# A change to a kernel

A Trainium2 kernel in raw Bass. Each change is traced through the code before it is run; then its result is given, and at the end why.

## The inputs

From the reference program:

~~~python
kernel_name = 'mk_lm_tower_d1_tok_ids1024_r4_413bc0'
~~~

The reference program's inputs, by name, type and shape:

~~~text
x: int32 [8, 512]
L0_tok_embed_table: float32 [500, 256]
L0_tok_conv_w: float32 [256, 1, 31]
L0_tok_conv_b: float32 [256]
L0_attn_w_qkv: float32 [256, 3072]
L0_attn_w_out: float32 [1024, 256]
L0_attn_b_out: float32 [256]
L0_ffn_router_w: float32 [8, 256]
L0_ffn_w1: float32 [256, 3072]
L0_ffn_w2: float32 [3072, 256]
~~~

## The kernel

This version passes the check below. Parts that the changes do not touch are left out, as marked.

~~~python
from contextlib import ExitStack
from dataclasses import dataclass
from typing import Callable
import concourse.bass as bass
from concourse import mybir
F32 = mybir.dt.float32
F32R = mybir.dt.float32r
BF16 = mybir.dt.bfloat16
I32 = mybir.dt.int32
U32 = mybir.dt.uint32
ALU = mybir.AluOpType
ACT = mybir.ActivationFunctionType
AX = mybir.AxisListType.X
P = 128
BATCHES, SEQ, DIM = 8, 512, 256
# ... lines 16 to 18 left out
HEADS, DH = 16, 64
INNER = HEADS * DH
SCALE = DH ** -0.5
EPS = 1e-5
BLK = 32
CG = P // BLK
NBLK = SEQ // BLK
GROUPS = DIM // CG
SETS = GROUPS // 4
WIN = 2 * BLK
PITCH = 64
KC = DIM // P
TT = SEQ // P
PAIRS = INNER // P
# ... lines 33 to 35 left out
PICKED = 14
# ... lines 37 to 43 left out
FC = MAXW // P
TOPK = 2
QROWS = TOKENS + P
FILLER_ROW = EXPERTS * QROWS
# ... lines 48 to 65 left out
class Batch:
    def __init__(self, n, par, half):
        self.n, self.par, self.half = n, par, half
    def nth(self, per, k):
        return self.n * per + k
    def is_first(self, count):
        return self.n < count
# ... lines 73 to 90 left out
class DownWeights:
# ... lines 92 to 94 left out
    def high(self, act, n):
        act.wait_ge(self.raw_in[n], 16)
        for src, dst in piece(self.store, n, self.hi):
            last = act.activation(dst, src, ACT.Copy)
        last.then_inc(self.hi_ready, 1)
    def low(self, dve, n, nth):
        dve.wait_ge(self.hi_ready, nth)
        for (src, hi), (_, dst) in zip(piece(self.store, n, self.hi), piece(self.store, n, self.lo)):
            last = dve.tensor_tensor(dst, src, hi.bitcast(F32), ALU.subtract)
# ... lines 104 to 116 left out
def tower(nc, x, embeddings, conv_w, conv_b, w_qkv, w_out, b_out, router_w, w1, w2, out):
    top = ExitStack()
    with top:
        bank = [top.enter_context(nc.psum_tensor(f"bank{i}", [P, 512], F32)) for i in range(8)]
# ... lines 121 to 124 left out
        taps_d = nc.dram_tensor("taps_d", [DIM + 1, PITCH], F32).ap()
# ... lines 126 to 142 left out
        with ExitStack() as attn_ctx:
            wv_t = sbuf(attn_ctx, "wv_t", [P, PAIRS, DIM])
            wo = sbuf(attn_ctx, "wo", [P, PAIRS, DIM])
# ... lines 146 to 180 left out
def convolve(nc, ctx, sem, bank, ident, x, embeddings, conv_w, conv_b, w_qkv, w_out, b_out,
# ... lines 182 to 222 left out
    def load_windows(eng, q):
        width = 16 * PITCH
        src = bass.AP(taps_d.tensor, 16 * q * PITCH, [[1, BLK], [GROUPS * PITCH, CG], [1, width]])
        eng.dma_start(windows[:, 16 * q:16 * q + 16, :].rearrange("p g w -> p (g w)"), src
# ... lines 227 to 229 left out
    def by_rows(src, dst):
        parts = [(src[:, 0:INNER], dst[:, 0:INNER])]
        for r in range(2):
            parts.append((src[:, INNER:].rearrange("p (j r x d) -> p r j x d", r=2, x=2, d=DH)[:, r],
                          dst[:, INNER:].rearrange("p (j x r d) -> p r j x d", r=2, x=2, d=DH)[:, r]))
        return parts
    with nc.Block() as block:
        @block.sync
        def _(sp):
# ... lines 239 to 255 left out
            for r in range(2):
                for c in range(2):
                    sp.dma_start(wo[DH * r:DH * r + DH, c::2],
                                 w_out.rearrange("(j r c e) n -> r c e j n", r=2, c=2, e=DH)[r, c]
# ... lines 260 to 267 left out
        def _(pool):
# ... lines 269 to 279 left out
            for k in range(KC):
                pool.wait_ge(wqk_hi_ready, k + 1)
                for (src, high), (_, low) in zip(by_rows(wqk[:, k], wqk_hi[:, k]), by_rows(wqk[:, k], wqk_lo[:, k])):
                    last = nc.gpsimd.tensor_tensor(low, src, high.bitcast(F32), ALU.subtract)
                last.then_inc(wqk_lo_ready, 1)
        @block.scalar
        def _(act):
# ... lines 287 to 303 left out
            def take_picked(pair):
                act.wait_ge(picked_psum, pair + 1)
                at = PICKED - 2 - 2 * pair
                nc.scalar.activation(rows[:, at:at + 2, :], bank[pair][:].rearrange("p (n c) -> p n c", n=2),
# ... lines 308 to 325 left out
            for k in range(KC):
                for src, high in by_rows(wqk[:, k], wqk_hi[:, k]):
                    last = nc.scalar.activation(high, src, ACT.Copy)
# ... lines 329 to 332 left out
        def _(dve):
# ... lines 334 to 340 left out
            nc.vector.tensor_reduce(same_ch[:], ident[:].rearrange("p (i c) -> p c i", c=CG), AX, ALU.add
                                    ).then_inc(masks_ready, 1)
            nc.vector.tensor_reduce(tail_rows[:], ident[:, P - CG * PAD:P], AX, ALU.add).then_inc(masks_ready, 1)
            nc.vector.tensor_reduce(head_rows[:], ident[:, 0:P - CG * PAD], AX, ALU.add).then_inc(masks_ready, 1)
# ... lines 345 to 358 left out
            def take_turned(s):
                dve.wait_ge(rows_turned, s + 1)
                src = bank[s % 4][:].rearrange("p (g s b) -> p g s b", g=4, s=NBLK)
                dst = turned[:, s % 4]
                nc.vector.tensor_copy(dst[:, :, 1:NBLK], src[:, :, 1:NBLK])
                nc.vector.tensor_scalar(dst[:, :, 0], src[:, :, 0], head_rows[:, 0:1], None, ALU.mult)
                nc.vector.tensor_scalar(dst[:, :, NBLK], src[:, :, 0], tail_rows[:, 0:1], None, ALU.mult
                                        ).then_inc(turned_ready, 1)
            def add_bias(s):
# ... lines 368 to 370 left out
                src = bank[4 + s % 4][:].rearrange("p (g c o) -> p g c o", g=4, c=CG)
                dst = h[:].rearrange("p o (c g) -> p g c o", c=CG)[:, 4 * s:4 * s + 4]
                bias = cb_all[:].rearrange("p (c g) -> p g c", c=CG)[:, 4 * s:4 * s + 4].unsqueeze(3
                    ).to_broadcast([P, 4, CG, BLK])
                nc.vector.tensor_tensor(dst, src, bias, ALU.add).then_inc(conv_added, 1)
# ... lines 376 to 399 left out
        def _(pe):
            def turn(s):
# ... lines 402 to 464 left out
            turn(0)
            turn(1)
            for s in range(SETS):
                if s + 2 < SETS:
                    turn(s + 2)
# ... lines 470 to 494 left out
def attend(nc, ctx, sem, bank, ident, base, base0, rw_t, w1, w2, h_d, store, h_in, loaded, h_stored, raw_in,
# ... lines 496 to 507 left out
    k_negmax = sbuf("k_negmax", [P, PAIRS])
    k_exps = sbuf("k_exps", [P, 2, SEQ])
    k_sum = sbuf("k_sum", [P, 2, PAIRS])
    k_inv = sbuf("k_inv", [P, PAIRS])
    k = sbuf("k", [P, TT, INNER])
    context = sbuf("context", [P, PAIRS, DH])
    g = sbuf("g", [P, PAIRS, DIM])
# ... lines 515 to 533 left out
    which = sbuf("which", [P, TOPK * TT, EXPERTS])
    counted = sbuf("counted", [P, TT * EXPERTS], BF16)
    place = sbuf("place", [P, TT, EXPERTS])
    placed = sbuf("placed", [P, TOPK * TT, EXPERTS])
    slotf = sbuf("slotf", [P, TOPK * TT])
    slot = sbuf("slot", [P, TOPK * TT], U32)
    before = sbuf("before", [P, P], BF16)
    every = sbuf("every", [P, P], BF16)
    expert_no = sbuf("expert_no", [P, EXPERTS])
    token_no = sbuf("token_no", [P, TT])
    row_last = k[:].rearrange("p t n -> p (t n)")[:, TT * INNER - TT * TOPK * ROW:].rearrange(
        "p (t c n) -> p t c n", t=TT, c=TOPK)
    def row_of(b):
        return row_last if b.is_last() else row[:]
    stored = [sem(f"stored{i}") for i in range(2)]
    consts_pool = sem("consts_pool")
    ln_chain, stats_ready, var_ready, rstd_ready, xn_ready = (
        sem(n) for n in ("ln_chain", "stats_ready", "var_ready", "rstd_ready", "xn_ready"))
    res_ready, qk_psum, xt_hi_ready, xt_lo_ready, q_chain = (
        sem(n) for n in ("res_ready", "qk_psum", "xt_hi_ready", "xt_lo_ready", "q_chain"))
    q_shifted, q_exp_ready, q_inv_ready, q_ready, k_max_ready = (
        sem(n) for n in ("q_shifted", "q_exp_ready", "q_inv_ready", "q_ready", "k_max_ready"))
    m_first_psum, m_first_hi, m_first_lo = (sem(n) for n in ("m_first_psum", "m_first_hi", "m_first_lo"))
    k_exp_ready, k_psum, k_ready, tail_chain, tail_psum = (
        sem(n) for n in ("k_exp_ready", "k_psum", "k_ready", "tail_chain", "tail_psum"))
    ctx_ready, g_ready, m_hi_ready, m_lo_ready, res_added = (
        sem(n) for n in ("ctx_ready", "g_ready", "m_hi_ready", "m_lo_ready", "res_added"))
    stats2_ready, var2_ready, rstd2_ready, row_ready, x2t_ready = (
        sem(n) for n in ("stats2_ready", "var2_ready", "rstd2_ready", "row_ready", "x2t_ready"))
    prob_exp_ready, counted_ready, rank_psum, slots_ready, queued = (
        sem(n) for n in ("prob_exp_ready", "counted_ready", "rank_psum", "slots_ready", "queued"))
    route_chain, logits_psum, logits_ready, dve_passed, pool_passed, pe_passed = (
# ... lines 566 to 571 stand in the diff
        return bank[3 + c % 2]
    def tail_bank(use):
        return bank[5 + use % 3]
    def g_bank(b, n):
        return bank[n] if b.is_last() else tail_bank(2 + n)
    def m_bank(b, kk):
        return bank[4 + kk][:, 0:DIM] if b.is_last() else tail_bank(6)[:, DIM * kk:DIM * kk + DIM]
    def last_sum(t):
        return bank[(6, 0, 1, 2)[t]][:, 0:DIM]
    def x2_bank(b, kk):
        return bank[4 + kk] if b.is_last() else tail_bank(9 + kk)
    def route_bank(b):
        return bank[3] if b.is_last() else tail_bank(11)
    def steps(engine, step):
        batches = [Batch(n, n % 2, n // 2) for n in range(BATCHES)]
        def at(n):
            return batches[n] if 0 <= n < BATCHES else None
        for n in range(-1, BATCHES):
            step(at(n), at(n - 1), at(n + 1), at(n - 2))
        return batches[-1], batches[-2]
    def sync(sp):
        @unless_none
        def load(b):
            if b.is_first(2):
                if b.n == 1:
                    for later in range(2, BATCHES):
                        store_h(sp, h_d, store, later).then_inc(h_stored, 16)
                return
            sp.wait_ge(xn_ready, b.nth(1, -1))
            sp.wait_ge(res_ready, b.nth(1, -1))
            if b.is_first(3):
                sp.wait_ge(h_stored, 16 * (BATCHES - 2))
# ... lines 604 to 607 left out
            if b.is_first(3) and b.n == 2:
# ... lines 609 to 622 left out
        def step(b, prev, nxt, old):
            load(nxt)
# ... lines 625 to 629 left out
    def gpsimd(pool):
# ... lines 631 to 660 left out
        def residual(b):
            pool.wait_ge(loaded[b.par], (b.half + 1) * 16)
            if not (b.is_first(2)):
                pool.wait_ge(stored[b.par], b.half * 16)
                pool.wait_ge(row_ready, b.nth(1, -1))
            elif b.n == 0:
# ... lines 667 to 670 left out
        def root(b, mv, ve, r, ready, mid, done):
# ... lines 672 to 674 left out
            nc.gpsimd.tensor_tensor(r[:], ve[:], minus_half[:], ALU.pow).then_inc(done, 1)
        @unless_none
        def root1(b):
            root(b, mean_var, var_eps, rstd, stats_ready, var_ready, rstd_ready)
        @unless_none
        def root2(b):
            root(b, mean_var2, var_eps2, rstd2, stats2_ready, var2_ready, rstd2_ready)
        @unless_none
        def q_norm(b, u):
            pool.wait_ge(q_inv_ready, b.nth(Q_UNITS, u + 1))
            v = q[:, b.par, u // 2, 512 * (u % 2):512 * (u % 2) + 512].rearrange("p (h d) -> p h d", d=DH)
            nc.gpsimd.tensor_tensor(v, v, q_inv[:, b.par, u].unsqueeze(2).to_broadcast([P, 8, DH]), ALU.mult
                                    ).then_inc(q_ready, 1)
        @unless_none
        def enqueue(b, first=0, upto=TOPK * TT):
            if first == 0:
                wait_apart(pool, slots_ready, b.nth(1, 1), pool_passed)
            for c in range(TOPK):
                for t in range(max(first - TT * c, 0), min(upto - TT * c, TT)):
                    pool.indirect_dma_start(
                        out=queue_d, in_=row_of(b)[:, t, c, :], in_offset=None,
                        out_offset=bass.IndirectOffsetOnAxis(ap=slot[:, TT * c + t:TT * c + t + 1], axis=0)
                    ).then_inc(queued, 16)
        @unless_none
        def w1_pads(last):
            pool.wait_ge(qk_psum, BATCHES * QK_USES)
            pool.wait_ge(tail_psum, last.nth(TAIL_USES, 2))
            for kk in range(KC):
                for part in range(2):
                    pad = w1_parts[kk][:, part].bitcast(F32)[:, WIDE * MAXW:]
                    nc.gpsimd.memset(pad.rearrange("p (e w) -> p e w", w=MAXW)[:, :, NARROW_W:MAXW], 0.0
                                     ).then_inc(w1_zero, 1)
        def step(b, prev, nxt, old):
            enqueue(old)
            q_norm(b, 0)
            q_norm(b, 1)
            q_norm(b, 2)
            q_norm(b, 3)
            q_norm(b, 4)
            q_norm(b, 5)
            q_norm(b, 6)
            q_norm(b, 7)
            root1(nxt)
            root2(prev)
            residual(nxt)
        last, ahead = steps(pool, step)
        w1_pads(last)
        enqueue(ahead, 0, 6)
        root2(last)
        enqueue(ahead, 6)
        enqueue(last)
    def scalar(act):
        def copy(dst, src, waits, done):
            for s, v in waits:
                act.wait_ge(s, v)
            nc.scalar.activation(dst, src, ACT.Copy).then_inc(done, 1)
        @unless_none
        def xt_high(b, kk):
            copy(xt_hi[:, b.par, kk], qk_bank(kk)[:], [(qk_psum, b.nth(QK_USES, kk + 1))], xt_hi_ready)
        @unless_none
        def q_exps(b, u):
            act.wait_ge(q_shifted, b.nth(Q_UNITS, u + 1))
            v = q[:, b.par, u // 2, 512 * (u % 2):512 * (u % 2) + 512]
            nc.scalar.activation(v, v, ACT.Exp, scale=SCALE).then_inc(q_exp_ready, 1)
        @unless_none
        def k_exp(b, c):
# ... lines 741 to 747 stand in the diff
            copy(k[:, :, P * c:P * c + P], k_bank(c)[:].rearrange("p (t e) -> p t e", t=TT),
                 [(k_psum, b.nth(PAIRS, c + 1))], k_ready)
        @unless_none
        def g_take(b, n):
            copy(g[:, 4 * (n // 2) + n % 2:4 * (n // 2) + 4:2], g_bank(b, n)[:].rearrange("p (a n) -> p a n", a=2),
                 [(tail_psum, b.nth(TAIL_USES, 3 + n))], g_ready)
        @unless_none
        def m_high(b):
            copy(m_hi[:], tail_bank(6)[:].rearrange("p (a n) -> p a n", a=2),
                 [(tail_psum, b.nth(TAIL_USES, 7))], m_hi_ready)
        def m_high_of(last, kk):
            waits, done = ((m_first_psum, 1), m_first_hi) if kk == 0 else ((tail_psum, last.nth(TAIL_USES, 7)), m_hi_ready)
            copy(m_hi[:, kk], m_bank(last, kk), [waits], done)
        @unless_none
        def x2_take(b, kk):
            copy(x2_t[:, kk], x2_bank(b, kk)[:], [(tail_psum, b.nth(TAIL_USES, 10 + kk))], x2t_ready)
        @unless_none
        def logits_take(b):
            copy(logits_t, route_bank(b)[:, 2 * P:3 * P], [(logits_psum, b.nth(1, 1))], logits_ready)
        @unless_none
        def prob_exp(b):
            act.wait_ge(tail_psum, b.nth(TAIL_USES, 12))
            logits = route_bank(b)[:, 0:P].rearrange("p (t e) -> p t e", t=TT)[:, :, 0:EXPERTS]
            nc.scalar.activation(prob[:], logits, ACT.Exp, scale=-1.0).then_inc(prob_exp_ready, 1)
        @unless_none
        def w1_high(last, kk):
            act.wait_ge(raw_in[kk], 16)
            act.wait_ge(qk_psum, BATCHES * QK_USES)
            if kk == 1:
                act.wait_ge(tail_psum, last.nth(TAIL_USES, 2))
# ... lines 778 to 784 stand in the diff
            q_exps(b, 2)
            g_take(prev, 0)
            g_take(prev, 1)
            q_exps(b, 3)
            g_take(prev, 2)
            g_take(prev, 3)
            q_exps(b, 4)
            q_exps(b, 5)
            q_exps(b, 6)
            q_exps(b, 7)
            k_exp(b, 0)
            m_high(prev)
            k_exp(b, 1)
            k_take(b, 0)
            k_exp(b, 2)
            k_exp(b, 3)
            k_take(b, 1)
            k_exp(b, 4)
            k_take(b, 2)
            k_exp(b, 5)
            k_take(b, 3)
            x2_take(prev, 0)
            x2_take(prev, 1)
            k_exp(b, 6)
            k_take(b, 4)
            xt_high(nxt, 0)
            xt_high(nxt, 1)
            k_exp(b, 7)
            k_take(b, 5)
            logits_take(prev)
            k_take(b, 6)
            k_take(b, 7)
# ... lines 817 to 829 left out
        logits_take(last)
        prob_exp(last)
    def vector(dve):
        dve.wait_ge(consts_pool, 9)
        def link(ins, chain, b, per, n, apart=False):
            ins.then_inc(chain, 1)
            if apart:
                wait_apart(dve, chain, b.nth(per, n), dve_passed)
            else:
                dve.wait_ge(chain, b.nth(per, n))
        @unless_none
        def ln_stats(b):
            dve.wait_ge(loaded[b.par], (b.half + 1) * 16)
            for t in range(TT):
                last = nc.vector.bn_stats(stats[:, t], h_in[:, b.par, t])
            link(last, ln_chain, b, LN_LINKS, 1, apart=True)
            for t in range(TT):
                last = nc.vector.bn_aggr(mean_var[:, t], stats[:, t])
            last.then_inc(stats_ready, 1)
        @unless_none
        def ln_apply(b):
            dve.wait_ge(rstd_ready, b.nth(1, 1))
            if not (b.is_first(1)):
                dve.wait_ge(qk_psum, b.nth(QK_USES, 2 - QK_USES))
            for t in range(TT):
                last = nc.vector.tensor_scalar(xn[:, t], h_in[:, b.par, t], mean_var[:, t, 0:1], rstd[:, t:t + 1],
                                               ALU.subtract, ALU.mult)
            last.then_inc(xn_ready, 1)
        @unless_none
        def xt_low(b, kk):
            dve.wait_ge(xt_hi_ready, b.nth(KC, kk + 1))
            nc.vector.tensor_tensor(xt_lo[:, b.par, kk], qk_bank(kk)[:], xt_hi[:, b.par, kk].bitcast(F32),
# ... lines 862 to 869 stand in the diff
            nc.vector.tensor_tensor(v, src, q_max[:, u % 2].unsqueeze(2).to_broadcast([P, 8, DH]), ALU.subtract
                                    ).then_inc(q_shifted, 1)
        @unless_none
        def q_total(b, u):
            dve.wait_ge(q_exp_ready, b.nth(Q_UNITS, u + 1))
            v = q[:, b.par, u // 2, 512 * (u % 2):512 * (u % 2) + 512].rearrange("p (h d) -> p h d", d=DH)
            link(nc.vector.tensor_reduce(q_sum[:, u % 2], v, AX, ALU.add), q_chain, b, Q_LINKS,
                 min(2 * u + 3, Q_LINKS))
# ... lines 878 to 887 stand in the diff
            if n == 0:
                dve.wait_ge(k_exp_ready, b.nth(PAIRS, PAIRS))
                link(nc.vector.reciprocal(k_inv[:], k_sum[:, b.par]), tail_chain, b, TAIL_LINKS, 1)
            dve.wait_ge(tail_psum, b.nth(TAIL_USES, n + 1))
            nc.vector.tensor_tensor(context[:, 4 * n:4 * n + 4],
                                    tail_bank(n)[:, 0:4 * DH].rearrange("p (a d) -> p a d", a=4),
                                    k_inv[:, 4 * n:4 * n + 4].unsqueeze(2).to_broadcast([P, 4, DH]), ALU.mult
                                    ).then_inc(ctx_ready, 1)
        @unless_none
        def m_low(b):
            dve.wait_ge(m_hi_ready, b.nth(1, 1))
            nc.vector.tensor_tensor(m_lo[:], tail_bank(6)[:].rearrange("p (a n) -> p a n", a=2),
                                    m_hi[:].bitcast(F32), ALU.subtract).then_inc(m_lo_ready, 1)
        def m_low_of(last, kk):
            if kk == 0:
                dve.wait_ge(m_first_hi, 1)
            else:
                dve.wait_ge(m_hi_ready, last.nth(1, 1))
            nc.vector.tensor_tensor(m_lo[:, kk], m_bank(last, kk), m_hi[:, kk].bitcast(F32), ALU.subtract
                                    ).then_inc(m_lo_ready if kk else m_first_lo, 1)
        def add_half(b, n):
            dve.wait_ge(tail_psum, b.nth(TAIL_USES, 8 + n))
            r = res[:, b.par, 2 * n:2 * n + 2]
            if b.is_last():
                nc.vector.tensor_tensor(r[:, 0], last_sum(2 * n), r[:, 0], ALU.add)
                last = nc.vector.tensor_tensor(r[:, 1], last_sum(2 * n + 1), r[:, 1], ALU.add)
            else:
                last = nc.vector.tensor_tensor(r, tail_bank(7 + n)[:].rearrange("p (t c) -> p t c", t=2), r, ALU.add)
            last.then_inc(res_added, 1)
        def stats_half(b, n):
            dve.wait_ge(res_added, b.nth(2, n + 1))
# ... lines 919 to 943 left out
        def ln2_apply(b):
            dve.wait_ge(rstd2_ready, b.nth(1, 1))
            if not (b.is_first(1) or b.is_last()):
# ... lines 947 to 976 left out
        def route_slots(b):
# ... lines 978 to 982 left out
                then(nc.vector.tensor_tensor(top_sum[:], best[:, :, 0], best[:, :, 1], ALU.add))
                then(nc.vector.tensor_scalar(top_sum[:], top_sum[:], 1e-20, None, ALU.add))
                then(nc.vector.reciprocal(top_sum[:], top_sum[:]))
                nc.vector.tensor_tensor(row_of(b)[:, :, :, DIM], best[:, :, 0:TOPK],
                                        top_sum[:].unsqueeze(2).to_broadcast([P, TT, TOPK]), ALU.mult)
                then(nc.vector.tensor_copy(row_of(b).bitcast(I32)[:, :, :, DIM + 1],
                                           token_no[:].unsqueeze(2).to_broadcast([P, TT, TOPK])))
                then(nc.vector.tensor_scalar(token_no[:], token_no[:], float(SEQ), None, ALU.add))
            def next_base():
                then(nc.vector.tensor_tensor(base[:], rank[:, TT], base[:], ALU.add))
            rank = route_bank(b)[:, P:P + (TT + 1) * EXPERTS].rearrange("p (t e) -> p t e", e=EXPERTS)
            if b.is_last():
                gates()
            dve.wait_ge(rank_psum, b.nth(1, 1))
            then(nc.vector.tensor_tensor(place[:], rank[:, 0:TT], base[:].unsqueeze(1).to_broadcast(
                [P, TT, EXPERTS]), ALU.add))
            if not b.is_last():
                next_base()
                gates()
            for c in range(TOPK):
                last = nc.vector.tensor_tensor(placed[:, TT * c:TT * c + TT], which[:, TT * c:TT * c + TT],
                                               place[:], ALU.mult)
            then(last)
            then(nc.vector.tensor_reduce(slotf[:], placed[:], AX, ALU.add))
            if b.is_last():
                dve.wait_ge(queued, b.nth(16 * TOPK * TT, 0))
            nc.vector.tensor_copy(slot[:], slotf[:]).then_inc(slots_ready, 1)
            if b.is_last():
                next_base()
            assert n[0] == ROUTE_LINKS, n[0]
        def w1_low(kk, part):
# ... lines 1014 to 1020 stand in the diff
            q_total(b, 0)
            q_shift(b, 2)
            q_total(b, 1)
            context_take(prev, 0)
            context_take(prev, 1)
            route_slots(old)
            q_shift(b, 3)
            q_total(b, 2)
            q_shift(b, 4)
            q_total(b, 3)
            q_shift(b, 5)
            q_total(b, 4)
            q_shift(b, 6)
            q_total(b, 5)
            q_shift(b, 7)
            q_total(b, 6)
            q_total(b, 7)
            k_max(b, 0)
            ln_stats(nxt)
            m_low(prev)
            k_max(b, 1)
            add_attention(prev)
            ln2_stats(prev)
            k_max(b, 2)
            k_max(b, 3)
            ln2_apply(prev)
            k_max(b, 4)
            k_max(b, 5)
            ln_apply(nxt)
            k_max(b, 6)
            k_max(b, 7)
            xt_low(nxt, 0)
            xt_low(nxt, 1)
# ... lines 1054 to 1075 left out
        space, at = x2_t[:].rearrange("p k n -> p (k n)"), [0]
        def taken(rows, n):
            at[0] += n
            return space[0:rows, at[0] - n:at[0]]
# ... lines 1080 to 1090 left out
        chained(nc.vector.tensor_copy(table.tiles[:], table.count_i[:]))
        dve.wait_ge(table.consts, 4)
        chained(nc.vector.tensor_tensor(upto_tiles, table.upto[:], table.tiles[:].unsqueeze(1).to_broadcast(
            [P, EXPERTS, EXPERTS]), ALU.mult))
        chained(nc.vector.tensor_reduce(table.end[:], upto_tiles, AX, ALU.add))
        full = [1, TABLE, EXPERTS]
        chained(nc.vector.tensor_tensor(passed, table.end[0:1].unsqueeze(1).to_broadcast(full),
                                     table.tile_no[:].unsqueeze(2).to_broadcast(full), ALU.is_le))
        chained(nc.vector.tensor_reduce(expert_f, passed, AX, ALU.add))
        chained(nc.vector.tensor_tensor(passed, passed, table.tiles[0:1].unsqueeze(1).to_broadcast(full),
                                        ALU.mult))
        chained(nc.vector.tensor_reduce(start_f, passed, AX, ALU.add))
        chained(nc.vector.tensor_tensor(start_f, table.tile_no[:], start_f, ALU.subtract))
        chained(nc.vector.tensor_scalar(start_f, start_f, float(P), None, ALU.mult))
        chained(nc.vector.scalar_tensor_tensor(out=start_f, in0=expert_f, scalar=float(QROWS), in1=start_f,
                                            op0=ALU.mult, op1=ALU.add))
        chained(nc.vector.tensor_copy(table.row_of[:], start_f))
        chained(nc.vector.memset(differs[:, 0:1], 0.0))
        chained(nc.vector.tensor_tensor(differs[:, 1:], expert_f[:, 1:], expert_f[:, 0:TABLE - 1], ALU.not_equal))
        chained(nc.vector.tensor_scalar(table.apart[:], differs, 16.0, None, ALU.mult))
        chained(nc.vector.tensor_scalar(expert_f, expert_f, float(EXPERTS - 1), None, ALU.min))
        pairs = expert_f.rearrange("p (n u) -> p n u", u=2)
        chained(nc.vector.scalar_tensor_tensor(out=word2, in0=pairs[:, :, 1], scalar=float(EXPERTS),
                                               in1=pairs[:, :, 0], op0=ALU.mult, op1=ALU.add))
        pairs = word2.rearrange("p (n u) -> p n u", u=2)
        chained(nc.vector.scalar_tensor_tensor(out=word4, in0=pairs[:, :, 1], scalar=float(EXPERTS ** 2),
                                               in1=pairs[:, :, 0], op0=ALU.mult, op1=ALU.add))
        pairs = word4.rearrange("p (n u) -> p n u", u=2)
        nc.vector.scalar_tensor_tensor(out=table.word_of[:], in0=pairs[:, :, 1], scalar=float(EXPERTS ** 4),
                                       in1=pairs[:, :, 0], op0=ALU.mult, op1=ALU.add).then_inc(table.ready, 1)
    def tensor(pe):
        pe.wait_ge(consts_pool, 9)
# ... lines 1123 to 1139 stand in the diff
                      (route_chain, ROUTE_LINKS, BEST_LINKS + 2)]
        def tail_free(b, use):
            prev = use - 3
            if prev < 0 and first(b):
                return
            done, per, n = TAIL_READS[prev % TAIL_USES]
            pe.wait_ge(done, b.nth(per, n if prev >= 0 else n - per))
        @unless_none
        def xt(b, kk):
            pe.wait_ge(xn_ready, b.nth(1, 1))
            qk_free(b, kk)
            for t in range(TT):
                last = nc.tensor.transpose(qk_bank(kk)[:, P * t:P * t + P], xn[:, t, P * kk:P * kk + P], ident[:])
            last.then_inc(qk_psum, 1)
        def split_product(o, pairs):
            n = 0
            for lh, ll, rh, rl in pairs:
                for a, c in ((lh, rh), (lh, rl), (ll, rh)):
                    n += 1
                    last = nc.tensor.matmul(o, a, c, start=(n == 1), stop=(n == 3 * len(pairs)))
            return last
        @unless_none
        def q_unit(b, u):
# ... lines 1163 to 1179 stand in the diff
        def k_turn(b, c):
            pe.wait_ge(k_exp_ready, b.nth(PAIRS, c + 1))
            if c >= 2 or not first(b):
                pe.wait_ge(k_ready, b.nth(PAIRS, c - 1))
            for t in range(TT):
                last = nc.tensor.transpose(k_bank(c)[:, P * t:P * t + P], k_exps[:, c % 2, P * t:P * t + P],
                                           ident[:])
            last.then_inc(k_psum, 1)
        @unless_none
        def context_of(b, n):
            pe.wait_ge(q_ready, b.nth(Q_UNITS, Q_UNITS))
            pe.wait_ge(k_ready, b.nth(PAIRS, PAIRS))
            tail_free(b, n)
            for a in range(4):
                for t in range(TT):
                    for r in range(2):
                        c, d = P * (4 * n + a) + DH * r, DH * head_at(4 * n + a, r)
                        last = nc.tensor.matmul(
                            tail_bank(n)[DH * r:DH * r + DH, DH * a:DH * a + DH], k[:, t, c:c + DH],
                            q[:, b.par, t, d:d + DH], start=(t == 0), stop=(t == TT - 1),
                            tile_position=(0, DH * r))
            last.then_inc(tail_psum, 1)
        @unless_none
        def g_of(b, n):
            pe.wait_ge(ctx_ready, b.nth(2, n + 1))
            if not b.is_last():
                tail_free(b, 2 + 2 * n)
                tail_free(b, 3 + 2 * n)
            pe.sem_inc(pe_passed, 1)
            for i in range(2):
                for x in range(2):
                    for r in range(2):
                        a = 4 * n + 2 * i + x
                        last = nc.tensor.matmul(
                            g_bank(b, 2 * n + r)[DH * x:DH * x + DH, DIM * i:DIM * i + DIM],
                            context[DH * r:DH * r + DH, a], wo[DH * r:DH * r + DH, a], start=True, stop=True,
                            tile_position=(DH * r, DH * x))
            last.then_inc(tail_psum, 2)
        @unless_none
        def m_of(b):
            pe.wait_ge(g_ready, b.nth(4, 4))
            tail_free(b, 6)
            for kk in range(KC):
                for a in range(PAIRS):
                    last = nc.tensor.matmul(tail_bank(6)[:, DIM * kk:DIM * kk + DIM],
                                            wv_t[:, a, P * kk:P * kk + P], g[:, a],
                                            start=(a == 0), stop=(a == PAIRS - 1))
            last.then_inc(tail_psum, 1)
        def m_of_last(b):
            for first in range(0, PAIRS, 4):
                pe.wait_ge(g_ready, b.nth(4, first // 2 + 2))
                for kk in range(KC):
                    for a in range(first, first + 4):
                        last = nc.tensor.matmul(m_bank(b, kk), wv_t[:, a, P * kk:P * kk + P], g[:, a],
                                                start=(a == 0), stop=(a == PAIRS - 1))
# ... lines 1235 to 1255 left out
        def attention_of(b):
            pe.wait_ge(m_hi_ready, b.nth(1, 1))
            pe.wait_ge(m_lo_ready, b.nth(1, 1))
            for n in range(2):
                tail_free(b, 7 + n)
                for a in range(2):
                    t = P * (2 * n + a)
                    last = split_product(tail_bank(7 + n)[:, DIM * a:DIM * a + DIM], [
# ... lines 1264 to 1266 left out
        @unless_none
        def x2_turn(b):
            pe.wait_ge(row_ready, b.nth(1, 1))
            for kk in range(KC):
                if not b.is_last():
                    tail_free(b, 9 + kk)
                for t in range(TT):
                    last = nc.tensor.transpose(x2_bank(b, kk)[:, P * t:P * t + P],
                                               row_of(b)[:, t, 0, P * kk:P * kk + P], ident[:])
                last.then_inc(tail_psum, 1)
        @unless_none
        def router(b):
            pe.wait_ge(x2t_ready, b.nth(KC, KC))
            if not b.is_last():
                tail_free(b, 11)
            for kk in range(KC):
                for t in range(TT):
                    last = nc.tensor.matmul(route_bank(b)[COLS * t:COLS * t + COLS, 2 * P:3 * P], rw_t[:, kk],
                                            x2_t[:, kk, P * t:P * t + P], start=(kk == 0), stop=(kk == KC - 1),
                                            tile_position=(0, COLS * t))
            last.then_inc(logits_psum, 1)
        @unless_none
        def router_turn(b):
            pe.wait_ge(logits_ready, b.nth(1, 1))
            nc.tensor.transpose(route_bank(b)[:, 0:P], logits_t, ident[:]).then_inc(tail_psum, 1)
        @unless_none
        def ranks(b):
            pe.wait_ge(counted_ready, b.nth(1, 1))
            for t in range(TT + 1):
                o = route_bank(b)[:, P + EXPERTS * t:P + EXPERTS * t + EXPERTS]
                terms = [(every, s) for s in range(t)] + [(before, t)] * (t < TT)
                for n, (a, s) in enumerate(terms):
# ... lines 1299 to 1305 stand in the diff
            q_unit(b, 1)
            q_unit(b, 2)
            context_of(prev, 0)
            ranks(old)
            context_of(prev, 1)
            q_unit(b, 3)
            q_unit(b, 4)
            g_of(prev, 0)
            q_unit(b, 5)
            g_of(prev, 1)
            q_unit(b, 6)
            q_unit(b, 7)
            k_unit(b, 0)
            m_of(prev)
            k_unit(b, 1)
            k_turn(b, 0)
            attention_of(prev)
            k_unit(b, 2)
            k_turn(b, 1)
            k_unit(b, 3)
            k_unit(b, 4)
            k_turn(b, 2)
            k_unit(b, 5)
            k_turn(b, 3)
            x2_turn(prev)
            k_unit(b, 6)
            k_turn(b, 4)
            k_unit(b, 7)
            xt(nxt, 0)
            xt(nxt, 1)
            k_turn(b, 5)
            router(prev)
            k_turn(b, 6)
        last, ahead = steps(pe, step)
        k_turn(last, 7)
# ... lines 1341 to 1353 left out
def experts(nc, ctx, sem, bank, ident, store, table, queue_d, out, w1_parts, w1_lo_ready, w1_zero, w2_split, queued,
# ... lines 1355 to 1377 left out
    def adds_before(turn, u):
        return turn * (SLOTS // RING) + u // RING
# ... lines 1380 to 1398 left out
    def sync(sp):
# ... lines 1400 to 1403 left out
        def load(j, at):
            if j >= SLOTS:
                sp.wait_ge(row_used, j - SLOTS + 1)
            sp.dma_start(rows[:, j % SLOTS], queue_d[bass.ds(at, P), :]).then_inc(rows_in[j % SLOTS], 16)
# ... lines 1408 to 1440 left out
    def scalar(act):
# ... lines 1442 to 1455 left out
        def take_y(turn, u):
            need(act, down_done, turn * SLOTS + u + 1)
            need(act, added[u % RING], adds_before(turn, u) * 16)
            nc.scalar.activation(y[:, u % RING], bank[6 + u % 2][:, 0:DIM], ACT.Copy).then_inc(y_ready, 1)
        def step(words, turn, u, width):
            j = turn * SLOTS + u
# ... lines 1462 to 1467 left out
            if 2 <= j <= TILES + 1:
                take_y(turn, u - 2)
# ... lines 1470 to 1472 left out
        for e in range(EXPERTS):
            at = act.value_load(table.end_i[0:1, e:e + 1], min_val=0, max_val=FILLER_ROW)
            act.dma_start(queue_d[bass.ds(at, P), :], table.filler[:]).then_inc(table.filled, 16)
# ... lines 1476 to 1479 left out
    def vector(dve):
# ... lines 1481 to 1484 left out
        def take_token(turn, u):
            need(dve, added[u % RING], adds_before(turn - 1, u + RING) * 16)
# ... lines 1487 to 1498 left out
        def step(words, turn, u, width):
            j = turn * SLOTS + u
            if j < TILES:
                square(j, u, width)
                take_token(turn, u)
# ... lines 1504 to 1513 left out
    def tensor(pe):
        def x_turn(j, u, slot, turn):
            need(pe, rows_in[slot], (turn + 1) * 16)
# ... lines 1517 to 1521 left out
        def split_product(o, pairs, parts):
            n = 0
            for lh, ll, rh, rl in pairs:
                for a, c in ((lh, rh), (lh, rl), (ll, rh)):
                    n += 1
                    last = nc.tensor.matmul(o, a, c, start=(n == 1), stop=(n == parts))
            return last
        def up(j, u, e, width):
# ... lines 1530 to 1532 left out
            split_product(bank[2 + u % 2][:, 0:width], [
# ... lines 1534 to 1543 left out
        def down(j, u, e, width):
# ... lines 1545 to 1548 left out
            at = [bass.ds(e * (FC * DIM) + f * DIM, DIM) for f in range(chunks)]
            split_product(bank[6 + u % 2][:, 0:DIM], [
                (a_hi[:, u % 2, P * f:P * f + P], a_lo[:, u % 2, P * f:P * f + P], hi[:, at[f]], lo[:, at[f]])
# ... lines 1552 to 1554 left out
        def step(words, turn, u, width):
            j = turn * SLOTS + u
            if j < TILES:
                up(j, u, expert_at(words, j), width)
            if j + AHEAD < TILES:
                x_turn(j + AHEAD, u, (u + AHEAD) % SLOTS, turn + (u + AHEAD) // SLOTS)
# ... lines 1561 to 1593 left out
~~~

## The check

Each version is built for the chip and then run in the instruction-level simulator with its race detector on. The run must end, and the outputs must be finite and agree with the reference within bounds. A version can fail by a data race, a semaphore race, a deadlock, NaN or inf, wrong values, a read of memory that it has not written, or a refusal by the build. The simulator fills memory that was never written with NaN and refuses most reads of bytes that still belong to an earlier tile. The race detector takes semaphore waits and drains, with what follows from them, as order. Queue order serves between TensorE's matmuls and transposes, except in the row-tile case below; on another engine it does not order a compute instruction's write after an earlier compute instruction's read, whatever the distance. It also counts as data races, when nothing orders them, two engines on one PSUM bank and 32-partition quadrant, reads included; two matmuls from different row tiles of one tiling mode into one bank and quadrant; and two Pool instructions in which different Q7 cores both read or both write the same 16 partitions, the cores being counted from each operand's start partition. A wait on an engine's compute instruction covers its earlier compute instructions. Most reads of SBUF or PSUM bytes last written under another tensor's name are refused, padding included.

## Change 1, to the kernel above

~~~diff
--- before.py
+++ after.py
@@ -566,6 +566,10 @@
         sem(n) for n in ("route_chain", "logits_psum", "logits_ready", "dve_passed", "pool_passed", "pe_passed"))
     QK_USES, Q_UNITS, TAIL_USES = 2 + 2 * TT + PAIRS, 2 * TT, 12
     LN_LINKS, Q_LINKS, TAIL_LINKS, BEST_LINKS, ROUTE_LINKS = 1, 2 * Q_UNITS, 2, 6, 15
+    def q_use(b, u):
+        return 2 + 2 * u if b.is_first(1) else 2 + u
+    def k_use(b, c):
+        return 3 + 2 * c if b.is_first(1) else 2 + Q_UNITS + c
     def qk_bank(use):
         return bank[use % 3]
     def k_bank(c):
@@ -741,7 +745,7 @@
             act.wait_ge(k_max_ready, b.nth(PAIRS, c + 1))
             if c >= 2 or not (b.is_first(1)):
                 act.wait_ge(k_psum, b.nth(PAIRS, c - 1))
-            nc.scalar.activation(k_exps[:, c % 2], qk_bank(10 + c)[:], ACT.Exp, bias=k_negmax[:, c:c + 1],
+            nc.scalar.activation(k_exps[:, c % 2], qk_bank(k_use(b, c))[:], ACT.Exp, bias=k_negmax[:, c:c + 1],
                                  accum_out=k_sum[:, b.par, c:c + 1]).then_inc(k_exp_ready, 1)
         @unless_none
         def k_take(b, c):
@@ -778,7 +782,19 @@
             for src, dst in piece(store, kk, w1_parts[kk][:, 0]):
                 done = nc.scalar.activation(dst, src, ACT.Copy)
             done.then_inc(w1_hi_ready, 1)
+        def first_step(b, nxt):
+            for c in range(PAIRS):
+                q_exps(b, c)
+                if c >= 2:
+                    k_take(b, c - 2)
+                k_exp(b, c)
+            xt_high(nxt, 0)
+            xt_high(nxt, 1)
+            k_take(b, 6)
+            k_take(b, 7)
         def step(b, prev, nxt, old):
+            if b and b.is_first(1):
+                return first_step(b, nxt)
             prob_exp(old)
             q_exps(b, 0)
             q_exps(b, 1)
@@ -862,8 +878,8 @@
                                     ALU.subtract).then_inc(xt_lo_ready, 1)
         @unless_none
         def q_shift(b, u):
-            dve.wait_ge(qk_psum, b.nth(QK_USES, u + 3))
-            src = qk_bank(2 + u)[:].rearrange("p (h d) -> p h d", d=DH)
+            dve.wait_ge(qk_psum, b.nth(QK_USES, q_use(b, u) + 1))
+            src = qk_bank(q_use(b, u))[:].rearrange("p (h d) -> p h d", d=DH)
             link(nc.vector.tensor_reduce(q_max[:, u % 2], src, AX, ALU.max), q_chain, b, Q_LINKS,
                  2 * u + 1 - (u > 0))
             v = q[:, b.par, u // 2, 512 * (u % 2):512 * (u % 2) + 512].rearrange("p (h d) -> p h d", d=DH)
@@ -878,10 +894,10 @@
             nc.vector.reciprocal(q_inv[:, b.par, u], q_sum[:, u % 2]).then_inc(q_inv_ready, 1)
         @unless_none
         def k_max(b, c):
-            dve.wait_ge(qk_psum, b.nth(QK_USES, 11 + c))
+            dve.wait_ge(qk_psum, b.nth(QK_USES, k_use(b, c) + 1))
             if not (b.is_first(1)):
                 dve.wait_ge(k_exp_ready, b.nth(PAIRS, c + 1 - PAIRS))
-            nc.vector.tensor_reduce(k_negmax[:, c:c + 1], qk_bank(10 + c)[:], AX, ALU.max, negate=True
+            nc.vector.tensor_reduce(k_negmax[:, c:c + 1], qk_bank(k_use(b, c))[:], AX, ALU.max, negate=True
                                     ).then_inc(k_max_ready, 1)
         @unless_none
         def context_take(b, n):
@@ -1014,7 +1030,23 @@
             dve.wait_ge(w1_hi_ready, kk + 1)
             hi, lo = (piece(store, kk, w1_parts[kk][:, n])[part] for n in range(2))
             return nc.vector.tensor_tensor(lo[1], hi[0], hi[1].bitcast(F32), ALU.subtract)
+        def first_step(b, nxt):
+            q_shift(b, 0)
+            k_max(b, 0)
+            for u in range(1, Q_UNITS):
+                q_shift(b, u)
+                q_total(b, u - 1)
+                k_max(b, u)
+                if u == 5:
+                    ln_stats(nxt)
+                if u == 6:
+                    ln_apply(nxt)
+            q_total(b, Q_UNITS - 1)
+            xt_low(nxt, 0)
+            xt_low(nxt, 1)
         def step(b, prev, nxt, old):
+            if b and b.is_first(1):
+                return first_step(b, nxt)
             q_shift(b, 0)
             route_best(old)
             q_shift(b, 1)
@@ -1123,17 +1155,18 @@
         def first(b):
             return b.is_first(1)
         def qk_free(b, use):
-            prev = use - 3
-            if prev < 0:
+            at, turn = use - 3, 0
+            if at < 0:
                 if first(b):
                     return
-                pe.wait_ge(k_exp_ready, b.nth(PAIRS, prev + 1))
-            elif prev < 2:
-                pe.wait_ge(xt_lo_ready, b.nth(KC, prev + 1))
-            elif prev < 2 + Q_UNITS:
-                pe.wait_ge(q_shifted, b.nth(Q_UNITS, prev - 1))
+                at, turn = at + QK_USES, -1
+            if at < KC:
+                return pe.wait_ge(xt_lo_ready, b.nth(KC, at + 1))
+            if b.n + turn == 0:
+                done, n = (k_exp_ready if at % 2 else q_shifted), (at - 2) // 2
             else:
-                pe.wait_ge(k_exp_ready, b.nth(PAIRS, prev - 9))
+                done, n = (q_shifted, at - 2) if at < 2 + Q_UNITS else (k_exp_ready, at - 2 - Q_UNITS)
+            pe.wait_ge(done, b.nth(Q_UNITS, n + 1 + turn * Q_UNITS))
         TAIL_READS = [(ctx_ready, 2, 1), (ctx_ready, 2, 2), (g_ready, 4, 1), (g_ready, 4, 2),
                       (g_ready, 4, 3), (g_ready, 4, 4), (m_lo_ready, 1, 1), (res_added, 2, 1),
                       (res_added, 2, 2), (x2t_ready, 2, 1), (x2t_ready, 2, 2),
@@ -1163,17 +1196,17 @@
             if u == 0:
                 pe.wait_ge(xt_hi_ready, b.nth(KC, KC))
                 pe.wait_ge(xt_lo_ready, b.nth(KC, KC))
-            qk_free(b, 2 + u)
+            qk_free(b, q_use(b, u))
             t, c = P * (u // 2), 512 * (u % 2)
-            split_product(qk_bank(2 + u)[:], [
+            split_product(qk_bank(q_use(b, u))[:], [
                 (xt_hi[:, b.par, kk, t:t + P], xt_lo[:, b.par, kk, t:t + P],
                  wqk_hi[:, kk, c:c + 512], wqk_lo[:, kk, c:c + 512]) for kk in range(KC)]
             ).then_inc(qk_psum, 1)
         @unless_none
         def k_unit(b, c):
-            qk_free(b, 10 + c)
+            qk_free(b, k_use(b, c))
             w = slice(INNER + P * c, INNER + P * c + P)
-            split_product(qk_bank(10 + c)[:], [
+            split_product(qk_bank(k_use(b, c))[:], [
                 (wqk_hi[:, kk, w], wqk_lo[:, kk, w], xt_hi[:, b.par, kk], xt_lo[:, b.par, kk])
                 for kk in range(KC)]).then_inc(qk_psum, 1)
         @unless_none
@@ -1299,7 +1332,18 @@
                     last = nc.tensor.matmul(o, a[:], counted[:, EXPERTS * s:EXPERTS * s + EXPERTS],
                                             start=(n == 0), stop=(n == len(terms) - 1))
             last.then_inc(rank_psum, 1)
+        def first_step(b, nxt):
+            for c in range(PAIRS):
+                q_unit(b, c)
+                if c >= 2:
+                    k_turn(b, c - 2)
+                k_unit(b, c)
+            xt(nxt, 0)
+            xt(nxt, 1)
+            k_turn(b, 6)
         def step(b, prev, nxt, old):
+            if b and b.is_first(1):
+                return first_step(b, nxt)
             q_unit(b, 0)
             k_turn(prev, 7)
             router_turn(old)
~~~

### Trace

1. Hunks in order.
 - 566: adds `q_use` and `k_use`. Batch 0 gets q at 2, 4, ..., 16 and k at 3, 5, ..., 17; other batches keep 2+u and 10+c.
 - 741: `k_exp` reads `qk_bank(k_use(b, c))`.
 - 778: ScalarE gains `first_step`, interleaving `q_exps`, `k_take`, `k_exp`.
 - 862 and 878: `q_shift` and `k_max` take their `qk_psum` value and bank from the new index.
 - 1014: VectorE gains `first_step`, with `ln_stats(nxt)` at u == 5 and `ln_apply(nxt)` at u == 6.
 - 1123: `qk_free` is rewritten.
 - 1163: `q_unit` and `k_unit` use the new index.
 - 1299: TensorE gains `first_step`. No hunk touches the GpSimd `step`.

2. Do use numbers match increments? QK_USES = 2 + 8 + 8 = 18. For batch 0, TensorE issues xt 0 and 1 in the n = -1 step, then q0, k0, q1, k1, ..., q7, k7. These raise `qk_psum` to 1, 2, 3, 4, 5, ..., 18. `q_shift(b, 0)` waits for 3, `k_max(b, 0)` for 4, a middle pair q4 and k4 for 11 and 12, and `k_max(b, 7)` for 18. All agree. Since 18 % 3 = 0, the banks keep rotating across batches.

3. Does `qk_free` name the reader of use - 3?
 - Batch 0, use 3: at = 0, `xt_lo_ready` 1, the reader of use 0.
 - Use 5: at = 2, even, `q_shifted` n = 0, value 1: q0 sat at use 2.
 - Use 6: at = 3, `k_exp_ready` 1: k0 sat at use 3.
 - Use 17: at = 14, `q_shifted` 7: q6 sat at 14.
 - Batch 1, use 0: at = 15, turn = -1, `k_exp_ready` 8 + 7 - 8 = 7: k6 at 15.
 - Batch 1, use 1: at = 16, `q_shifted` 8: q7. Use 2: at = 17, `k_exp_ready` 8: k7.
 - Batch 1, use 13: at = 10, `k_exp_ready` 9, k0 of batch 1 at use 10.
 - Batch 2, use 0: at = 15, else branch, n = 5, value 16 + 6 - 8 = 14: k5 of batch 1, use 15.
 Each bank's reader is covered, so no PSUM conflict arises from the new indexing.

4. Does dropping the rest of `step` lose work? At n = 0, prev = at(-1) and old = at(-2) are both None, so the guarded calls on them do nothing. Some decorators stand in left-out lines, but the passing code called the same helpers with None at this step. The n = -1 step has b None, so `if b and b.is_first(1)` falls through and batch 0's preparation still runs. `k_turn(b, 7)` still comes as `k_turn(prev, 7)` in the next step.

5. Is the `q_chain` count still in order? VectorE runs shift 0, shift 1, total 0, shift 2, total 1, ..., with `k_max` between them and not on that chain. `2 * u + 1 - (u > 0)` gives 1 for shift 0, 2 for shift 1; total 0 gives 3, shift 2 gives 4, shift 7 gives 14, total 6 gives 15, total 7 gives min(17, 16) = 16. The order matches, and `q_max[:, u % 2]` alternates as before.

6. ScalarE against TensorE: `k_turn(0)` stands before `k_unit(2)` and waits `k_exp_ready` 1, from `k_exp(0)`, which needs only `k_max(0)`. `k_take(0)` precedes `k_exp(2)` and needs `k_psum` 1 from `k_turn(0)`. `k_turn(2)` before `k_unit(4)` needs `k_ready` 1, which `k_take(0)` gives. `k_exp(2)` writes `k_exps[:, 0]` after `k_psum` 1. No cycle appears among these three engines in this part.

7. Can `ln_apply(nxt)` pass where it now stands? It starts with `dve.wait_ge(rstd_ready, b.nth(1, 1))`. For nxt = batch 1 the value is 1 + 1 = 2. Its printed increment is in `root`, `...ALU.pow).then_inc(done, 1)`, with done = `rstd_ready` from `root1`. Batch 0's `root1` in the n = -1 step supplies 1. The second must come from `root1(nxt)` in GpSimd's n = 0 step.

8. Where does that `root1(nxt)` stand? The unchanged GpSimd `step` reads `enqueue(old)`, `q_norm(b, 0)` through `q_norm(b, 7)`, then `root1(nxt)`. For b = batch 0, `q_norm` waits `pool.wait_ge(q_inv_ready, b.nth(Q_UNITS, u + 1))`: 7 for u = 6 and 8 for u = 7. A wait blocks the queue behind it; the Trainium skill's page on PSUM calls the GpSimd queue strict FIFO. So the second `rstd_ready` increment requires `q_inv_ready` = 8.

9. Who raises `q_inv_ready`? `q_total` does, by `nc.vector.reciprocal(q_inv[:, b.par, u], ...).then_inc(q_inv_ready, 1)`. The VectorE trips are:
 - u = 1: shift 1, total 0, k_max 1.
 - u = 5: shift 5, total 4, k_max 5, `ln_stats(nxt)`.
 - u = 6: shift 6, total 5, k_max 6, `ln_apply(nxt)`.
 - u = 7: shift 7, total 6, k_max 7; after the loop, total 7.
 At `ln_apply(nxt)` only totals 0 to 5 have been issued, so `q_inv_ready` can be at most 6.

10. The cycle follows. VectorE waits for `rstd_ready` 2. GpSimd holds at `q_norm(b, 6)` wanting `q_inv_ready` 7, ahead of `root1(nxt)`. Total 6, which would give 7, is behind VectorE's wait. The former order placed `ln_apply(nxt)` after `q_total(b, 7)` and `k_max(b, 5)`, so GpSimd could drain all eight units first.

11. Could another engine release it? ScalarE's `q_exps(b, 7)` waits `q_shifted` 8, from shift 7, also behind the wait. No printed line on another engine increments `rstd_ready` or `q_inv_ready`. The left-out GpSimd lines 631 to 660 precede `step` and lie before `root`, so they hold no printed `root1` call; the step body itself is printed in full.

12. Forecast: bank indices, counts and `qk_free` hold. The early `ln_apply(nxt)` in the VectorE `first_step` closes a cycle with the unchanged GpSimd order. It is met in batch 0 on every schedule and no race found stands before it. The run is expected to stop with VectorE at `rstd_ready` 2 and GpSimd at `q_inv_ready` 7.

Verdict before the run: it deadlocks (chance of passing: 2 in 100).

### Result

The version deadlocked.

~~~text
DeadlockException: Deadlock detected!
simulate(): machine quiescent with 9 timeline(s) still parked — deadlock:
  Core 0: DVE waits for PL, PL waits for DVE.
  The program has branches, so an instruction said to be still to come may never run.
  Core 0: DVE is stuck at I-6915 (EventSemaphore, just before kernel.py:871): rstd_ready (Sem164) is 1 and must be >= 2. PL I-3307 (TensorTensor, kernel.py:679) would add 1, but comes 4 instructions after I-3300, where PL is stuck; 6 more instructions would add to it.
  Core 0: PL is stuck at I-3300 (TensorTensor, kernel.py:690): q_inv_ready (Sem173) is 6 and must be >= 7. DVE I-6927 (Reciprocal, kernel.py:894) would add 1, but comes 8 instructions after I-6915, where DVE is stuck; 57 more instructions would add to it.
  Core 0: SP is stuck at I-822 (DMACopy, kernel.py:625): res_added (Sem188) is 0 and must be >= 2. DVE I-7030 (TensorTensor, kernel.py:931) would add 1, but comes 65 instructions after I-6915, where DVE is stuck; 15 more instructions would add to it.
  Core 0: ACT is stuck at I-4073 (Activation, kernel.py:742): q_shifted (Sem171) is 7 and must be >= 8. DVE I-6923 (TensorTensor, kernel.py:886) would add 1, but comes 6 instructions after I-6915, where DVE is stuck; 56 more instructions would add to it.
  Core 0: PE is stuck at I-10123 (EventSemaphore, just before kernel.py
~~~

## Trying a fix

Steps 7 to 10 found this cycle: DVE parks at rstd_ready 1 of 2, PL at q_inv_ready 6 of 7; ACT and SP follow, and the PE line is cut. Batch 0 needs `root1(nxt)` between `q_norm` 4 and 5, which keeps the early `ln_apply(nxt)`.

~~~diff
--- before.py
+++ after.py
@@ -716,8 +716,12 @@
             q_norm(b, 3)
             q_norm(b, 4)
+            early = b is not None and b.is_first(1)
+            if early:
+                root1(nxt)
             q_norm(b, 5)
             q_norm(b, 6)
             q_norm(b, 7)
-            root1(nxt)
+            if not early:
+                root1(nxt)
             root2(prev)
             residual(nxt)
~~~

`q_total(b, 4)` and `ln_stats(nxt)` both precede `ln_apply(nxt)` on VectorE, so GpSimd can pass `q_norm(b, 4)` and `root1(nxt)` and supply `rstd_ready` 2. Every count stays the same, and the step with b None still calls `root1`. The risk is an ordering that came only from `root1` following all eight `q_norm` calls, or a race in left-out lines that the deadlock hid. The printed waits show neither. Chance of passing: 86 in 100.

The patched version passed the check.

The run confirms that batch 0 completes with `ln_apply(nxt)` still at u == 6; the patched version was not run on a chip. The patch cures the fault and undoes no line of the change. It gives up the freedom of `q_norm(b, 5)` to run before `root1(nxt)`. "Batch 0 needs `root1(nxt)` between `q_norm` 4 and 5" is too strict: after `q_norm(b, 5)` would also do, since `q_total(b, 5)` precedes `ln_apply(nxt)`.

## Why change 1 failed

The rule comes from the code and the message: an engine's stream does not pass its own unmet wait. Before the change, all eight `q_total` calls stood ahead of `ln_apply(nxt)`, so GpSimd could finish its `q_norm` calls and reach `root1(nxt)`.

On a chip the same unsatisfiable waits would hang (not run); the Trainium skill's page on hangs lists an unsatisfiable set of semaphore waits as a cause.

The trace in hindsight. Steps 7 to 10 decided it and hold.

Step 4 leaned partly on decorators in left-out lines. Step 11 set the left-out GpSimd lines aside as holding no printed `root1` call; the message bears this out, placing the missing increment a few instructions after the stuck one. The pass of the patched version settles the doubts on use numbers, `qk_free` and the `q_chain` order for the simulator, since the only difference is the place of `root1(nxt)`.

To carry over. When a wait is moved earlier in one engine's step, find the increment that meets it in the other engine's stream, and check that every wait standing before that increment can be met without any instruction that stands behind the moved wait, directly or through a further engine.
